# Cross-attention, shared gated MLP and top-2 mixture of sixteen experts

A Trainium2 kernel in raw Bass, and a series of changes to it. Each change is traced through the code, then its result is given.

The kernel runs blocks in turn: setup, attention over 32 batches, a token block over eight chunks of four batches, sixteen experts, and a combine block. In the token block VectorE normalises rows, routes each token to two experts and adds the shared MLP's result into m.x. In the same block TensorE multiplies into PSUM, ScalarE applies activations and copies, and GpSimd scatters rows to DRAM by indirect DMA. The loops are software-pipelined: step c leads chunk c and trails chunk c - 1, and the expert block alternates two sets of buffers. Counting semaphores order the engines, most waits in the loops computed from the batch, chunk or expert number. GpSimd's one-element carrier in the expert block is written between two waits and is read by nobody.

## The inputs

The reference program's inputs, by name, type and shape:

~~~text
x: float32 [32, 100, 256]
ctx_1024: float32 [32, 361, 256]
g_xattn: float32 [1]
g_ffn: float32 [1]
L0_xattn_Wq: float32 [256, 256]
L0_xattn_Wk: float32 [256, 256]
L0_xattn_Wv: float32 [256, 256]
L0_xattn_Wo: float32 [256, 256]
L0_xattn_g_pre: float32 [256]
L0_xattn_b_pre: float32 [256]
L0_xattn_g_ln: float32 [256]
L0_xattn_b_ln: float32 [256]
L0_ffn_router_w: float32 [256, 16]
L0_ffn_router_b: float32 [16]
L0_ffn_w_gate: float32 [16, 256, 352]
L0_ffn_w_up: float32 [16, 256, 352]
L0_ffn_w_down: float32 [16, 352, 256]
L0_ffn_sw_gate: float32 [256, 352]
L0_ffn_sw_up: float32 [256, 352]
L0_ffn_sw_down: float32 [352, 256]
~~~

## The kernel

This version passes the check below. Parts that the changes do not touch are left out, as marked.

~~~python
import concourse.bass as bass
from concourse import mybir
from contextlib import ExitStack
F32 = mybir.dt.float32
BF16 = mybir.dt.bfloat16
U32 = mybir.dt.uint32
ALU = mybir.AluOpType
ACT = mybir.ActivationFunctionType
X = mybir.AxisListType.X
B, LQ, LK, D = 32, 100, 361, 256
H, DH = 16, 16
KH = D // 128
HH = H // KH
KT = 3
KN = [121, 120, 120]
KOFF = [0, 121, 241]
EPS = 1e-5
TEMP = 16.0
CLIP = 10000.0 * TEMP
BOUND = 0.99 * CLIP
SHARE = 8
FAR = 1e6
E, F, CAP = 16, 352, 500
FN = [128, 128, 96]
RT, RN = 4, 125
CB = 4
CN = CB * LQ
NC = B // CB
N = B * LQ
class Memory:
    pass
def setup(nc, ins, m):
# ... lines 33 to 47 left out
    with ExitStack() as ctx:
        def sb(name, shape, dt=F32):
            return ctx.enter_context(nc.sbuf_tensor(name, shape, dt))
        def sem(name):
            return ctx.enter_context(nc.semaphore(name))
# ... lines 53 to 64 left out
        np_ = ctx.enter_context(nc.psum_tensor("row_norm_psum", [128, 512], F32))
        op_ = ctx.enter_context(nc.psum_tensor("row_offset_psum", [128, 512], F32))
        block = ctx.enter_context(nc.Block())
        @block.sync
        def _(sp):
            for dst, src in loads:
                sp.dma_start(dst, src).then_inc(loaded, 16)
            sp.wait_ge(loaded, 16 * len(loads))
        @block.gpsimd
        def _(pool):
            nc.gpsimd.memset(m.ident[:, :], 0.0).then_inc(made, 1)
            nc.gpsimd.memset(m.headmask[:, :], 1.0).then_inc(made, 1)
            nc.gpsimd.memset(m.earlier[:, :], 1.0).then_inc(made, 1)
            nc.gpsimd.iota(m.expert_u[:, :], pattern=[[1, E]], base=0, channel_multiplier=0).then_inc(made, 1)
            nc.gpsimd.iota(m.token_u[:, :, :], pattern=[[N, 2], [LQ, B]], base=0, channel_multiplier=1
                           ).then_inc(made, 1)
            pool.wait_ge(made, 5)
            nc.gpsimd.affine_select(out=m.ident[:, :], in_=m.ident[:, :], compare_op=ALU.not_equal, fill=1.0,
                                    base=0, pattern=[[-1, 128]], channel_multiplier=1).then_inc(masks, 1)
            nc.gpsimd.affine_select(out=m.headmask[:, :], in_=m.headmask[:, :], compare_op=ALU.is_ge, fill=0.0,
                                    base=0, pattern=[[-DH, HH]], channel_multiplier=1).then_inc(masks, 1)
            nc.gpsimd.affine_select(out=m.earlier[:, :], in_=m.earlier[:, :], compare_op=ALU.is_ge, fill=0.0,
                                    base=-1, pattern=[[1, LQ]], channel_multiplier=-1).then_inc(masks, 1)
            pool.wait_ge(masks, 3)
            nc.gpsimd.affine_select(out=m.headmask[:, :], in_=m.headmask[:, :], compare_op=ALU.is_ge, fill=0.0,
                                    base=DH - 1, pattern=[[DH, HH]], channel_multiplier=-1).then_inc(masks, 1)
        @block.vector
        def _(dve):
# ... lines 93 to 134 left out
            dve.wait_ge(bound_step, 6)
            nc.vector.tensor_scalar(inside[:, :], largest[:, :], BOUND * BOUND, None, ALU.is_lt).then_inc(bound_step, 1)
            dve.wait_ge(bound_step, 7)
            nc.vector.tensor_copy(m.inside[:, :], inside[:, :])
        @block.tensor
        def _(pe):
            pe.wait_ge(squared, 2)
            for i, w in enumerate((m.wq, m.wk)):
                cols = slice(i * D, (i + 1) * D)
                for k in range(KH):
                    nc.tensor.matmul(np_[0:1, cols], m.ones[:, 0:1], wsq[i][:, k, :], start=k == 0, stop=k == KH - 1)
                for k in range(KH):
                    last = nc.tensor.matmul(op_[0:1, cols], m.gb_pre[:, 1, k:k + 1], w[:, k, :],
                                            start=k == 0, stop=k == KH - 1)
            last.then_inc(summed, 1)
        @block.scalar
        def _(act):
            act.wait_ge(loaded, 16 * len(loads))
            nc.scalar.activation(m.tanh[:, :], m.gates[:, :], ACT.Tanh)
def attention(nc, ins, m):
    OT, OP = 24, 27
    RING = 10 + H + 2
    with ExitStack() as ctx:
        def sb(name, shape, dt=F32):
            return ctx.enter_context(nc.sbuf_tensor(name, shape, dt))
        def pair(name, shape, dt=F32):
            return [sb(f"{name}{s}", shape, dt) for s in range(2)]
        def sem(name):
            return ctx.enter_context(nc.semaphore(name))
# ... lines 164 to 206 left out
        scores = ctx.enter_context(nc.psum_tensor("scores", [128, 4, 512], F32))
        ring = [ctx.enter_context(nc.psum_tensor(f"ring{s}", [128, 512], F32)) for s in range(2)]
        ob = ctx.enter_context(nc.psum_tensor("o_bank", [128, 512], F32))
        db = ctx.enter_context(nc.psum_tensor("den_bank", [128, 512], F32))
# ... lines 211 to 251 left out
        BETWEEN = [("score", 3, 2), ("score", 3, 3), ("sum", 2, 0), ("sum", 2, 1),
# ... lines 253 to 255 left out
        CLIP_AT = {i + 1 - (i + 11 > OT): u for i, (kind, u, part) in enumerate(BETWEEN)
                   if kind == "score" and part == 3}
        def at(h):
            return 10 + h + (10 + h >= OT)
# ... lines 260 to 275 left out
        with nc.Block() as block:
            @block.sync
            def _(sp):
                def load(b, s, use):
                    sp.dma_start(raw[s][0:120, :, :],
                                 ins["ctx"][bass.ds(b, 1), 0:360, :].rearrange("o (p t) d -> p (o t) d", t=KT)
                                 ).then_inc(raw_loaded[s], 16)
                    sp.dma_start(raw[s][120:121, 0, :],
                                 ins["ctx"][bass.ds(b, 1), 360:361, :].rearrange("o p d -> p (o d)")
                                 ).then_inc(raw_loaded[s], 16)
                load(0, 0, 0)
                load(1, 1, 0)
                for e in range(E):
                    sp.dma_start(ins["xg"][e * CAP:(e + 1) * CAP, :].rearrange("(p t) d -> p t d", t=RT),
                                 m.zeros[0:RN, :, :]).then_inc(xg_zeroed, 16)
                for c in range(2 * NC):
                    sp.dma_start(ins["yt"][c * CN:(c + 1) * CN, :].rearrange("(p t) d -> p t d", t=CB),
                                 m.zeros[0:LQ, 0:CB, 0:D]).then_inc(yt_zeroed, 16)
                for b in range(2, 4):
                    sp.wait_ge(filled[1], nth(b - 2, 5))
                    load(b, b % 2, 1)
                with sp.Fori(2, B // 2) as it:
                    for s in range(2):
                        sp.wait_ge(filled[1], nth(it * 2 + s - 2, 5))
                        load(it * 2 + s, s, it)
                sp.wait_ge(xg_zeroed, 16 * E)
                sp.wait_ge(yt_zeroed, 16 * 2 * NC)
            @block.gpsimd
            def _(pool):
                def rstd(b, s):
                    pool.wait_ge(stats_done, b + 1)
                    nc.gpsimd.tensor_tensor(var[s][:, :], m.mv[s][:, :, 1], m.eps[:, 0:KT + 1], ALU.add
                                            ).then_inc(rstd_step, 1)
                    pool.wait_ge(rstd_step, 2 * b + 1)
                    nc.gpsimd.tensor_tensor(rs[s][:, :], var[s][:, :], m.minus_half[:, 0:KT + 1],
                                            ALU.pow).then_inc(rstd_step, 1)
                def rstd_again(b, s):
                    pool.wait_ge(stats2_done, b + 1)
                    nc.gpsimd.tensor_tensor(var2[s][:, :], mv2[s][:, 1:2], m.eps[0:LQ, 0:1], ALU.add
                                            ).then_inc(rstd2_step, 1)
                    pool.wait_ge(rstd2_step, 2 * b + 1)
                    nc.gpsimd.tensor_tensor(rs2[s][:, :], var2[s][:, :], m.minus_half[0:LQ, 0:1],
                                            ALU.pow).then_inc(rstd2_step, 1)
                def q_blocks(b, s, src, dst):
                    if src is qh:
                        pool.wait_ge(qh_done, b + 1)
                    else:
                        pool.wait_ge(emptied[1], nth(b, 3))
                    for k in range(KH):
                        last = nc.gpsimd.tensor_tensor(
# ... lines 326 to 328 left out
                def max_diagonal(b, s, k):
                    pool.wait_ge(mneg_done, 2 * b + k + 1)
                    nc.gpsimd.tensor_tensor(
                        mdiag[s][:, HH * k:HH * (k + 1), :],
# ... lines 333 to 342 left out
                def step(b, s, prev, this, following, after):
                    if following:
                        q_blocks(b + 1, 1 - s, qh, qbh[1 - s])
                    if prev:
                        o_rstd(b - 1, 1 - s)
                    if after:
                        rstd(b + 2, s)
                    if following:
                        q_blocks(b + 1, 1 - s, ql, qbl[1 - s])
                    if after:
                        rstd_again(b + 2, s)
                    if following:
                        for k in range(KH):
                            max_diagonal(b + 1, 1 - s, k)
# ... lines 357 to 362 left out
                def after_wait(semaphore, count):
                    dve.wait_ge(semaphore, count)
                    nc.vector.memset(carrier_v[:, :], 0.0)
# ... lines 366 to 501 left out
            def _(act):
                def evacuate(b, pos, dst, src, then=None):
                    act.wait_ge(filled[pos % 2], nth(b, pos))
                    nc.scalar.activation(dst, src, ACT.Copy).then_inc(then or emptied[pos % 2], 1)
                def exps(b, u):
                    k, t = u // KT, u % KT
# ... lines 508 to 526 left out
                def step(b, s, prev, this, following, after):
                    n = 1 - s
                    if this:
                        exps(b, 0)
                        exps(b, 1)
                    if following:
                        if not (isinstance(b, int) and b == -1):
                            act.wait_ge(qb_done, 2 * b + 2)
                        evacuate(b + 1, 3, qh[:, :, :].rearrange("p k q -> p (k q)"), ring[1][:, 0:KH * LQ], qh_done)
                        evacuate(b + 1, 4, cT[:, 0, :], ring[0][:, 0:LK])
                    if prev:
                        take_o(b - 1, n)
                    if following:
                        evacuate(b + 1, 5, cT[:, 1, :], ring[1][:, 0:LK])
                        evacuate(b + 1, 6, kh[n][:, 0, :], ring[0][:, 0:LK], kh_done)
                    if this:
                        exps(b, 2)
                    if following:
                        evacuate(b + 1, 7, kh[n][:, 1, :], ring[1][:, 0:LK], kh_done)
                        evacuate(b + 1, 8, v[n][0:KN[0], 0, :], ring[0][0:KN[0], 0:D])
                        evacuate(b + 1, 9, v[n][0:KN[1], 1:3, :].rearrange("p t d -> p (t d)"),
                                 ring[1][0:KN[1], 0:2 * D])
                    if this:
                        exps(b, 3)
                        exps(b, 4)
                    if prev:
                        evacuate(b + 1, OT, olT[:, :, :].rearrange("p k q -> p (k q)"), ring[OT % 2][:, 0:KH * LQ])
                    if this:
                        exps(b, 5)
                    if prev:
                        evacuate(b + 1, OP, batch(m.proj, b - 1), ring[OP % 2][0:LQ, 0:D])
                        nc.scalar.activation(batch(m.h2, b - 1), ol[n][:, :], ACT.Copy).then_inc(ol_kept, 1)
                    if after:
                        normalise(b + 2, s)
# ... lines 561 to 737 left out
def mlp_weights(nc, ctx, name):
    return (ctx.enter_context(nc.sbuf_tensor(f"{name}_gate", [128, KH, F], F32)),
            ctx.enter_context(nc.sbuf_tensor(f"{name}_up", [128, KH, F], F32)),
            ctx.enter_context(nc.sbuf_tensor(f"{name}_down", [128, len(FN), D], F32)))
def tokens(nc, ins, m):
    NF = len(FN)
    with ExitStack() as ctx:
        def sb(name, shape, dt=F32):
            return ctx.enter_context(nc.sbuf_tensor(name, shape, dt))
        def pair(name, shape, dt=F32):
            return [sb(f"{name}{s}", shape, dt) for s in range(2)]
        def psum(name, shape):
            return ctx.enter_context(nc.psum_tensor(name, shape, F32))
        def sem(name):
            return ctx.enter_context(nc.semaphore(name))
# ... lines 753 to 779 left out
        far = sb("far", [LQ, 2, CB])
        inverse = sb("exp_sum_inv", [LQ, CB])
        den, den_eps, den_inv = (sb(f"weight_sum{n}", [LQ, CB]) for n in ("", "_eps", "_inv"))
        wn = sb("weight_norm", [LQ, 2, CB])
        wg, wu, wd = mlp_weights(nc, ctx, "shared")
        sg = pair("shared_silu", [128, CN])
        hid = sb("shared_hidden", [128, NF, CN])
        gp = [psum(f"gate_psum{s}", [128, 512]) for s in range(2)]
        up = [psum(f"up_psum{s}", [128, 512]) for s in range(2)]
        dn = psum("down_psum", [128, 2, D])
        tp = [psum(f"hT_psum{k}", [128, 512]) for k in range(KH)]
        pp = psum("positions_psum", [128, 512])
        lpart, ppart = tp[0][0:LQ, CN:CN + CB * E], pp[0:LQ, 0:CB * E]
        w_loaded = sem("shared_loaded")
        gelu_done, y_done, x1_done = sem("gelu_done"), sem("y_done"), sem("x1_done")
        bn_done, stats_done, rstd_step = sem("h_bn_done"), sem("h_stats_done"), sem("h_rstd_step")
        h_done, base_done, h_kept = sem("h_done"), sem("base_done"), sem("h_kept")
        t_done, t_emptied, logits_done = sem("h_t_done"), sem("h_t_emptied"), sem("logits_done")
        r, below_done, exp_done = sem("route_step"), sem("below_max_done"), sem("router_exp_done")
# ... lines 799 to 802 left out
        def batches(t, c):
            return t[:, bass.ds(c * CB, CB), 0:D]
        def batch(t, c, j):
            return t[:, bass.ds(c * CB + j, 1), 0:D].rearrange("p o d -> p (o d)")
        def over_chunks(eng, step):
            for c in range(2):
                step(c, c % 2, True, c > 0)
            with eng.Fori(1, NC // 2 - 1) as it:
                for s in range(2):
                    step(it * 2 + s, s, True, True)
            for c in range(NC - 2, NC + 1):
                step(c, c % 2, c < NC, True)
        def after_first(c, n=1):
            return not (isinstance(c, int) and c < n)
        with nc.Block() as block:
            @block.sync
            def _(sp):
                load_mlp(sp, (wg, wu, wd), ins["sw_gate"], ins["sw_up"], ins["sw_down"], w_loaded)
                sp.wait_ge(w_loaded, 16 * MLP_LOADS)
            @block.vector
            def _(dve):
                def statistics(c, s):
                    dve.wait_ge(y_done, c + 1)
                    nc.vector.scalar_tensor_tensor(batches(m.x, c), y[s][:, :, :], m.tanh[0:LQ, 0:1],
                                                   batches(m.x, c), ALU.mult, ALU.add).then_inc(x1_done, 1)
                    dve.wait_ge(x1_done, c + 1)
                    nc.vector.memset(carrier[:, :], 0.0)
# ... lines 830 to 846 left out
                def base(c, s):
                    dve.wait_ge(h_done, c + 1)
                    nc.vector.scalar_tensor_tensor(batches(m.x, c), h[s][:, :, :], m.tanh[0:LQ, 1:2],
                                                   batches(m.x, c), ALU.mult, ALU.add).then_inc(base_done, 1)
                def wide(t):
                    return t.unsqueeze(2).to_broadcast([LQ, CB, E])
                STEPS = 19
                def then(c, i, ins_, carry=False):
                    ins_.then_inc(r, 1)
                    dve.wait_ge(r, STEPS * c + i)
                    if carry:
                        nc.vector.memset(carrier[:, :], 0.0)
                def below_max(c):
                    dve.wait_ge(logits_done, c + 1)
                    then(c, 1, nc.vector.tensor_tensor(lg[:, :, :], lpart.rearrange("p (j e) -> p j e", e=E),
                                                       m.br[:, :].unsqueeze(1).to_broadcast([LQ, CB, E]), ALU.add))
                    then(c, 2, nc.vector.reduce_max(top[:, :], lg[:, :, :], axis=X))
                    nc.vector.tensor_tensor(below[:, :, :], lg[:, :, :], wide(top[:, :]), ALU.subtract
                                            ).then_inc(below_done, 1)
                def choose(c):
                    dve.wait_ge(exp_done, c + 1)
                    then(c, 3, nc.vector.reduce_sum(total[:, :], ex[:, :, :], axis=X))
                    then(c, 4, nc.vector.reciprocal(inverse[:, :], total[:, :]))
                    then(c, 5, nc.vector.tensor_tensor(pr[:, :, :], ex[:, :, :], wide(inverse[:, :]), ALU.mult), True)
                    for j in range(CB):
                        last = nc.vector.max(v8[:, j, :], pr[:, j, :])
                    then(c, 6, last, True)
                    for j in range(CB):
                        last = nc.vector.max_index(i8[:, j, :], v8[:, j, :], pr[:, j, :])
                    then(c, 7, last)
                    then(c, 8, nc.vector.tensor_copy(idx[:, :, :], i8[:, :, 0:2].rearrange("p b k -> p k b")))
                    for k in range(2):
                        last = nc.vector.tensor_tensor(oh[:, k, :, :], wide(idx[:, k, :]),
# ... lines 880 to 884 left out
                def place(c, s):
# ... lines 886 to 899 left out
                    nc.vector.tensor_tensor(m.scatter_at[:, :, bass.ds(c * CB, CB)], slot[:, :, :], far[:, :, :],
                                            ALU.add).then_inc(routed, 1)
                    then(c, 15, nc.vector.tensor_tensor(den[:, :], v8[:, :, 0], v8[:, :, 1], ALU.add))
                    then(c, 16, nc.vector.tensor_scalar(den_eps[:, :], den[:, :], 1e-9, None, ALU.add))
# ... lines 904 to 907 left out
                    then(c, 19, nc.vector.scalar_tensor_tensor(m.weight[:, :, bass.ds(c * CB, CB)], wn[:, :, :],
                                                               m.tanh[0:LQ, 1:2], within[:, :, :],
                                                               ALU.mult, ALU.mult))
                def hidden(c, s, f):
                    n = NF * c + f
                    dve.wait_ge(silu_done, n + 1)
                    if f == 0 and after_first(c):
                        dve.wait_ge(down_done, 2 * c)
                    q = (f + s) % 2
                    nc.vector.tensor_tensor(hid[0:FN[f], f, :], sg[q][0:FN[f], :], up[q][0:FN[f], 0:CN],
                                            ALU.mult).then_inc(hid_done, 1)
                def add(c, i):
                    dve.wait_ge(down_done, 2 * c + i + 1)
                    rows = m.x[:, bass.ds(c * CB + 2 * i, 2), :]
                    nc.vector.scalar_tensor_tensor(rows, dn[0:LQ, :, :], m.tanh[0:LQ, 1:2], rows,
                                                   ALU.mult, ALU.add).then_inc(added, 1)
                def step(c, s, lead, trail):
                    t = 1 - s
                    if trail:
                        below_max(c - 1)
                    if lead:
                        statistics(c, s)
                    if trail:
                        hidden(c - 1, t, 0)
                    if lead:
                        normalise(c, s)
                    if trail:
                        choose(c - 1)
                        hidden(c - 1, t, 1)
                        hidden(c - 1, t, 2)
                    if lead:
                        base(c, s)
                    if trail:
                        add(c - 1, 0)
                        place(c - 1, t)
                        add(c - 1, 1)
                nc.vector.memset(run[0][:, :], 0.0)
                nc.vector.memset(run_b[:, :], 0.0)
                over_chunks(dve, step)
            @block.gpsimd
            def _(pool):
                def residual(c, s):
                    pool.wait_ge(gelu_done, c + 1)
                    if after_first(c, 2):
                        pool.wait_ge(x1_done, c - 1)
                    nc.gpsimd.tensor_tensor(y[s][:, :, :], ge[s][:, :, :], batches(m.h2, c), ALU.add
                                            ).then_inc(y_done, 1)
                def rstd(c, s):
                    pool.wait_ge(stats_done, c + 1)
                    nc.gpsimd.tensor_tensor(var[s][:, :], mv[s][:, :, 1], m.eps[0:LQ, 0:CB], ALU.add
                                            ).then_inc(rstd_step, 1)
                    pool.wait_ge(rstd_step, 2 * c + 1)
                    nc.gpsimd.tensor_tensor(rs[s][:, :], var[s][:, :], m.minus_half[0:LQ, 0:CB],
                                            ALU.pow).then_inc(rstd_step, 1)
                def scatter(c):
                    pool.wait_ge(routed, c + 1)
                    pool.wait_ge(h_kept, c + 1)
                    for k, src in enumerate((m.h2, m.proj)):
                        for b in range(c * CB, (c + 1) * CB):
                            nc.gpsimd.indirect_dma_start(
                                out=ins["xg"],
                                out_offset=bass.IndirectOffsetOnAxis(ap=m.scatter_at[:, k, b:b + 1], axis=0),
                                in_=src[:, b, :], in_offset=None, bounds_check=E * CAP - 1, oob_is_err=False
                            ).then_inc(scattered, 16)
                residual(0, 0)
                for c in range(NC + 2):
                    if c < NC:
                        rstd(c, c % 2)
                    if c > 1:
                        scatter(c - 2)
                    if c + 1 < NC:
                        residual(c + 1, (c + 1) % 2)
                pool.wait_ge(scattered, 16 * 2 * B)
            @block.tensor
            def _(pe):
                pe.wait_ge(w_loaded, 16 * MLP_LOADS)
                def transposes(c, s):
                    pe.wait_ge(h_done, c + 1)
# ... lines 986 to 992 left out
                def logits(c, s):
                    pe.wait_ge(t_emptied, 2 * c + 2)
                    for j in range(CB):
                        for k in range(KH):
                            last = nc.tensor.matmul(lpart[:, j * E:(j + 1) * E], hT[s][:, k, j * LQ:(j + 1) * LQ],
                                                    m.wr[:, k, :], start=k == 0, stop=k == KH - 1)
                    last.then_inc(logits_done, 1)
                def positions(c):
# ... lines 1001 to 1007 left out
                    nc.tensor.matmul(ppart, m.ones_b[0:LQ, 0:LQ],
                                     run_b[:, :].unsqueeze(1).to_broadcast([LQ, CB, E]),
                                     start=False, stop=True).then_inc(counted, 1)
                def gate_up(c, s, f):
                    n = NF * c + f
                    q = (f + s) % 2
                    if not (isinstance(c, int) and n < 2):
                        pe.wait_ge(hid_done, n - 1)
                    for w, bank in ((wg, gp[q]), (wu, up[q])):
                        for k in range(KH):
                            last = nc.tensor.matmul(bank[0:FN[f], 0:CN], w[:, k, 128 * f:128 * f + FN[f]],
                                                    hT[s][:, k, :], start=k == 0, stop=k == KH - 1)
                    last.then_inc(gu_done, 1)
                def down(c, i):
                    if i == 0:
                        pe.wait_ge(hid_done, NF * (c + 1))
                    if i or after_first(c):
                        pe.wait_ge(added, 2 * c + i)
                    for j in range(2):
                        for f in range(NF):
                            rows = slice((2 * i + j) * LQ, (2 * i + j + 1) * LQ)
                            last = nc.tensor.matmul(dn[0:LQ, j, :], hid[0:FN[f], f, rows],
                                                    wd[0:FN[f], f, :], start=f == 0, stop=f == NF - 1)
                    last.then_inc(down_done, 1)
                def step(c, s, lead, trail):
                    t = 1 - s
                    if trail:
                        for f in range(NF):
                            gate_up(c - 1, t, f)
                    if lead:
                        transposes(c, s)
                    if trail:
                        down(c - 1, 0)
                        positions(c - 1)
                    if lead:
                        logits(c, s)
                    if trail:
                        down(c - 1, 1)
                over_chunks(pe, step)
            @block.scalar
            def _(act):
                def gelu(c, s):
                    if after_first(c, 2):
                        act.wait_ge(y_done, c - 1)
                    nc.scalar.activation(ge[s][:, :, :], batches(m.proj, c), ACT.Gelu).then_inc(gelu_done, 1)
                def silu(c, s, f):
                    n = NF * c + f
                    q = (f + s) % 2
                    act.wait_ge(gu_done, n + 1)
                    if not (isinstance(c, int) and n < 2):
                        act.wait_ge(hid_done, n - 1)
                    nc.scalar.activation(sg[q][0:FN[f], :], gp[q][0:FN[f], 0:CN], ACT.Silu).then_inc(silu_done, 1)
                def take(c, s):
                    act.wait_ge(t_done, c + 1)
                    for k in range(KH):
                        nc.scalar.activation(hT[s][:, k, :], tp[k][:, 0:CN], ACT.Copy).then_inc(t_emptied, 1)
                def keep(c, s):
                    act.wait_ge(h_done, c + 1)
                    for k, dst in enumerate((m.h2, m.proj)):
                        nc.scalar.activation(batches(dst, c), h[s][:, :, :], ACT.Copy)
                        last = nc.scalar.activation(dst[:, bass.ds(c * CB, CB), D], m.token[0:LQ, k, bass.ds(c * CB, CB)],
                                                    ACT.Copy)
                    last.then_inc(h_kept, 1)
                def step(c, s, lead, trail):
                    t = 1 - s
                    if trail:
                        act.wait_ge(below_done, c)
                        nc.scalar.activation(ex[:, :, :], below[:, :, :], ACT.Exp).then_inc(exp_done, 1)
                        for f in range(NF):
                            silu(c - 1, t, f)
                    if lead:
                        take(c, s)
                    if not isinstance(c, int) or c + 1 < NC:
                        gelu(c + 1, t)
                    if lead:
                        keep(c, s)
                gelu(0, 0)
                over_chunks(act, step)
MLP_LOADS = 4
def load_mlp(sp, weights, gate, up, down, loaded):
    wg, wu, wd = weights
    sp.dma_start(wg[:, :, :], gate.rearrange("(k p) f -> p k f", p=128)).then_inc(loaded, 16)
    sp.dma_start(wu[:, :, :], up.rearrange("(k p) f -> p k f", p=128)).then_inc(loaded, 16)
    sp.dma_start(wd[:, 0:2, :], down[0:256, :].rearrange("(k p) d -> p k d", p=128)).then_inc(loaded, 16)
    sp.dma_start(wd[0:FN[2], 2, :], down[256:F, :]).then_inc(loaded, 16)
def experts(nc, ins, m):
    NF = len(FN)
    with ExitStack() as ctx:
        def sb(name, shape, dt=F32):
            return ctx.enter_context(nc.sbuf_tensor(name, shape, dt))
        def pair(name, shape, dt=F32):
            return [sb(f"{name}{s}", shape, dt) for s in range(2)]
        def sem(name):
            return ctx.enter_context(nc.semaphore(name))
        w = [mlp_weights(nc, ctx, f"expert{s}") for s in range(2)]
        rows = pair("rows", [RN, RT, D + 1])
        at_f = pair("output_row", [RN, RT], U32)
        xT = pair("rows_T", [128, KH, CAP])
        sg = pair("expert_silu", [128, CAP])
        hid = pair("expert_hidden", [128, NF, CAP])
        y = pair("y", [RN, RT, D])
        carrier = sb("expert_carrier", [1, 1])
        gp = [ctx.enter_context(nc.psum_tensor(f"expert_gate_psum{s}", [128, 512], F32)) for s in range(2)]
        up = [ctx.enter_context(nc.psum_tensor(f"expert_up_psum{s}", [128, 512], F32)) for s in range(2)]
        dn = [ctx.enter_context(nc.psum_tensor(f"expert_down_psum{s}", [128, 2, D], F32)) for s in range(2)]
        tp = [ctx.enter_context(nc.psum_tensor(f"rowsT_psum{k}", [128, 512], F32)) for k in range(KH)]
        loaded = [sem(f"weights_loaded{s}") for s in range(2)]
        rows_loaded = [sem(f"rows_loaded{s}") for s in range(2)]
# ... lines 1116 to 1120 left out
        def over_experts(eng, step):
            for e in range(4):
                step(e, e % 2, e // 2)
            with eng.Fori(2, E // 2) as it:
                for s in range(2):
                    step(it * 2 + s, s, it)
        def new(e):
            return isinstance(e, int) and e < 2
        with nc.Block() as block:
            @block.sync
            def _(sp):
                def load(e, s, use):
                    if not new(e):
                        sp.wait_ge(numbered, e - 1)
                        sp.wait_ge(down_done, 2 * e - 2)
                    sp.dma_start(rows[s][:, :, :],
                                 ins["xg"][bass.ds(e * CAP, CAP), :].rearrange("(p t) d -> p t d", t=RT)
                                 ).then_inc(rows_loaded[s], 16)
                    load_mlp(sp, w[s], ins["w_gate"][bass.ds(e, 1), :, :].rearrange("o d f -> (o d) f"),
                             ins["w_up"][bass.ds(e, 1), :, :].rearrange("o d f -> (o d) f"),
                             ins["w_down"][bass.ds(e, 1), :, :].rearrange("o f d -> (o f) d"), loaded[s])
                over_experts(sp, load)
            @block.gpsimd
            def _(pool):
                def numbers(e, s, use):
                    pool.wait_ge(rows_loaded[s], use * 16 + 16)
                    if not new(e):
                        nc.gpsimd.tensor_tensor(carrier[:, :], m.eps[0:1, 0:1], m.eps[0:1, 0:1], ALU.add)
                        pool.wait_ge(scattered[s], use * (16 * RT))
                    nc.gpsimd.tensor_copy(at_f[s][:, :], rows[s][:, :, D]).then_inc(numbered, 1)
                def scatter(e, s, use):
                    for t in range(RT):
                        if t % 2 == 0:
                            pool.wait_ge(y_done[t // 2], e + 1)
                        if t == 0:
                            pool.wait_ge(numbered, e + 1)
                        nc.gpsimd.indirect_dma_start(
                            out=ins["yt"], out_offset=bass.IndirectOffsetOnAxis(ap=at_f[s][:, t:t + 1], axis=0),
                            in_=y[s][:, t, :], in_offset=None, bounds_check=2 * N - 1, oob_is_err=False
                        ).then_inc(scattered[s], 16)
                def step(e, s, use):
                    if not (isinstance(e, int) and e == 0):
                        scatter(e - 1, 1 - s, use if s else use - 1)
                    numbers(e, s, use)
                over_experts(pool, step)
                scatter(E - 1, 1, E // 2 - 1)
                for s in range(2):
                    pool.wait_ge(scattered[s], 16 * RT * (E // 2))
            @block.tensor
            def _(pe):
                def transposes(e, s, use):
                    pe.wait_ge(rows_loaded[s], use * 16 + 16)
                    for k in range(KH):
                        if not (isinstance(e, int) and e == 0):
                            pe.wait_ge(t_emptied, 2 * e - 1 + k)
                        for t in range(RT):
                            last = nc.tensor.transpose(tp[k][:, t * RN:(t + 1) * RN],
                                                       rows[s][:, t, k * 128:(k + 1) * 128], m.ident[0:RN, 0:RN])
                        last.then_inc(t_done, 1)
                def gate_up(e, s, use):
                    pe.wait_ge(loaded[s], use * (16 * MLP_LOADS) + 16 * MLP_LOADS)
                    pe.wait_ge(t_emptied, 2 * e + 2)
                    for f in range(NF):
                        n = NF * e + f
                        q = (f + s) % 2
                        if not (isinstance(e, int) and n < 2):
                            pe.wait_ge(hid_done, n - 1)
                        for wt, bank in ((w[s][0], gp[q]), (w[s][1], up[q])):
                            for k in range(KH):
                                last = nc.tensor.matmul(bank[0:FN[f], 0:CAP], wt[:, k, 128 * f:128 * f + FN[f]],
                                                        xT[s][:, k, :], start=k == 0, stop=k == KH - 1)
                        last.then_inc(gu_done, 1)
                def down(e, s):
                    pe.wait_ge(hid_done, NF * e + NF)
                    for i in range(2):
                        if not (isinstance(e, int) and e == 0):
                            pe.wait_ge(y_done[i], e)
                        for j in range(2):
                            t = 2 * i + j
                            for f in range(NF):
                                last = nc.tensor.matmul(dn[i][0:RN, j, :], hid[s][0:FN[f], f, t * RN:(t + 1) * RN],
                                                        w[s][2][0:FN[f], f, :], start=f == 0, stop=f == NF - 1)
                        last.then_inc(down_done, 1)
                def step(e, s, use):
                    transposes(e, s, use)
                    if not (isinstance(e, int) and e == 0):
                        down(e - 1, 1 - s)
                    gate_up(e, s, use)
                over_experts(pe, step)
                down(E - 1, 1)
            @block.scalar
            def _(act):
                def step(e, s, use):
                    for k in range(KH):
                        act.wait_ge(t_done, 2 * e + k + 1)
                        if not new(e):
                            act.wait_ge(gu_done, NF * e - NF)
                        nc.scalar.activation(xT[s][:, k, :], tp[k][:, 0:CAP], ACT.Copy).then_inc(t_emptied, 1)
                    for f in range(NF):
                        n = NF * e + f
                        q = (f + s) % 2
                        act.wait_ge(gu_done, n + 1)
                        if not (isinstance(e, int) and n < 2):
                            act.wait_ge(hid_done, n - 1)
                        nc.scalar.activation(sg[q][0:FN[f], :], gp[q][0:FN[f], 0:CAP], ACT.Silu).then_inc(silu_done, 1)
                over_experts(act, step)
            @block.vector
            def _(dve):
                def take_y(e, s, use):
                    for i in range(2):
                        dve.wait_ge(down_done, 2 * e + i + 1)
                        if not (isinstance(e, int) and e < 2):
                            dve.wait_ge(scattered[s], (16 * RT) * use)
                        nc.vector.tensor_copy(y[s][:, 2 * i:2 * i + 2, :], dn[i][0:RN, :, :]).then_inc(y_done[i], 1)
                def step(e, s, use):
                    if not (isinstance(e, int) and e == 0):
                        take_y(e - 1, 1 - s, use if s else use - 1)
                    for f in range(NF):
                        n = NF * e + f
                        q = (f + s) % 2
                        dve.wait_ge(silu_done, n + 1)
                        if not new(e) and f == 0:
                            dve.wait_ge(down_done, 2 * e - 2)
                        nc.vector.tensor_tensor(hid[s][0:FN[f], f, :], sg[q][0:FN[f], :], up[q][0:FN[f], 0:CAP],
                                                ALU.mult).then_inc(hid_done, 1)
                over_experts(dve, step)
                take_y(E - 1, 1, E // 2 - 1)
def combine(nc, ins, m, out):
    with ExitStack() as ctx:
        def sem(name):
            return ctx.enter_context(nc.semaphore(name))
        yb = [[ctx.enter_context(nc.sbuf_tensor(f"outputs{k}_{c}", [LQ, CB, D], F32)) for k in range(2)]
# ... lines 1253 to 1255 left out
        with nc.Block() as block:
            @block.sync
            def _(sp):
                for c in range(NC):
                    for k in range(2):
                        sp.dma_start(yb[c][k][:, :, :],
                                     ins["yt"][k * N + c * CN:k * N + (c + 1) * CN, :].rearrange("(b t) d -> t b d", t=LQ)
                                     ).then_inc(loaded[c][k], 16)
            @block.vector
            def _(dve):
                for c in range(NC):
                    for k, done in enumerate((first_added, added)):
                        dve.wait_ge(loaded[c][k], 16)
                        if k:
                            dve.wait_ge(first_added, c + 1)
                        for b in range(c * CB, (c + 1) * CB):
                            last = nc.vector.scalar_tensor_tensor(m.x[:, b, :], yb[c][k][:, b % CB, :],
                                                                  m.weight[:, k, b:b + 1], m.x[:, b, :],
                                                                  ALU.mult, ALU.add)
                        last.then_inc(done, 1)
            @block.scalar
            def _(act):
                for c in range(NC):
                    act.wait_ge(added, c + 1)
                    act.dma_start(out[c * CB:(c + 1) * CB, :, :].rearrange("b t d -> t b d"),
                                  m.x[:, c * CB:(c + 1) * CB, :]).then_inc(stored, 16)
                act.wait_ge(stored, 16 * NC)
def build(nc, ins, out):
    with ExitStack() as ctx:
        def sb(name, shape, dt=F32):
            return ctx.enter_context(nc.sbuf_tensor(name, shape, dt))
# ... lines 1287 to 1313 left out
def kernel(**inputs):
# ... lines 1315 to 1330 left out
    for name, a in given.items():
        a = np.ascontiguousarray(a)
        arrays[f"in_{name}"] = a
        aps[name] = nc.dram_tensor(f"in_{name}", a.shape, mybir.dt.from_np(a.dtype), kind="ExternalInput").ap()
    aps["xg"] = nc.dram_tensor("expert_rows", (E * CAP, D + 1), F32, kind="Internal").ap()
    aps["yt"] = nc.dram_tensor("expert_outputs", (2 * N, D), F32, kind="Internal").ap()
    out = nc.dram_tensor("out", (B, LQ, D), F32, kind="ExternalOutput").ap()
# ... lines 1338 to 1340 left out
~~~

## The check

Each version is built for the chip and then run in the instruction-level simulator with its race detector on. The run must end, and the outputs must be finite and agree with the reference within bounds. A version can fail by a data race (a PSUM bank conflict among them), a semaphore race, a deadlock, NaN or inf, wrong values, a read of memory that it has not written, or a refusal by the build. The simulator fills memory that was never written with NaN and refuses most reads of bytes that still belong to an earlier tile.

## Change 1, to the kernel above

~~~diff
--- before.py
+++ after.py
@@ -1106,7 +1106,7 @@
         sg = pair("expert_silu", [128, CAP])
         hid = pair("expert_hidden", [128, NF, CAP])
         y = pair("y", [RN, RT, D])
-        carrier = sb("expert_carrier", [1, 1])
+        carrier = sb("expert_carrier", [1, 5])
         gp = [ctx.enter_context(nc.psum_tensor(f"expert_gate_psum{s}", [128, 512], F32)) for s in range(2)]
         up = [ctx.enter_context(nc.psum_tensor(f"expert_up_psum{s}", [128, 512], F32)) for s in range(2)]
         dn = [ctx.enter_context(nc.psum_tensor(f"expert_down_psum{s}", [128, 2, D], F32)) for s in range(2)]
@@ -1142,18 +1142,20 @@
                 over_experts(sp, load)
             @block.gpsimd
             def _(pool):
+                def after_wait(i, semaphore, count):
+                    pool.wait_ge(semaphore, count)
+                    nc.gpsimd.tensor_tensor(carrier[:, i:i + 1], m.eps[0:1, 0:1], m.eps[0:1, 0:1], ALU.add)
                 def numbers(e, s, use):
-                    pool.wait_ge(rows_loaded[s], use * 16 + 16)
+                    after_wait(0, rows_loaded[s], use * 16 + 16)
                     if not new(e):
-                        nc.gpsimd.tensor_tensor(carrier[:, :], m.eps[0:1, 0:1], m.eps[0:1, 0:1], ALU.add)
-                        pool.wait_ge(scattered[s], use * (16 * RT))
+                        after_wait(1, scattered[s], use * (16 * RT))
                     nc.gpsimd.tensor_copy(at_f[s][:, :], rows[s][:, :, D]).then_inc(numbered, 1)
                 def scatter(e, s, use):
                     for t in range(RT):
                         if t % 2 == 0:
-                            pool.wait_ge(y_done[t // 2], e + 1)
+                            after_wait(2 + t // 2, y_done[t // 2], e + 1)
                         if t == 0:
-                            pool.wait_ge(numbered, e + 1)
+                            after_wait(4, numbered, e + 1)
                         nc.gpsimd.indirect_dma_start(
                             out=ins["yt"], out_offset=bass.IndirectOffsetOnAxis(ap=at_f[s][:, t:t + 1], axis=0),
                             in_=y[s][:, t, :], in_offset=None, bounds_check=2 * N - 1, oob_is_err=False
~~~

The change widens carrier to five columns and gives the expert block's GpSimd engine a helper, after_wait, that follows each wait with a small add into one column. Two things are to be checked: whether each write of a carrier column is ordered behind the previous write of that column, and whether the waits on y_done and numbered still cover every indirect_dma_start that reads y and at_f.

On GpSimd, `numbers(0, 0, 0)` writes column 0 and then copies at_f, which raises numbered to 1. scatter for expert 0 writes column 2 under y_done[0] >= 1, column 4 under numbered >= 1, and column 3. numbers for expert 1 writes column 0 and raises numbered to 2.

scatter for expert 1 opens with `after_wait(2 + t // 2, y_done[t // 2], e + 1)`, column 2 again, ahead of its own wait for numbered >= 2. The only GpSimd increment waited for so far is numbered at 1, from a copy issued before the first column-2 write. y_done[0] >= 2 leads back through take_y, down and the load of expert 2, which asks of GpSimd no more than numbered >= 1. The two writes of column 2 are unordered.

The DMA waits keep their places: t = 0 stands behind y_done[0] and numbered, t = 2 behind y_done[1]. The fault is a data race on carrier. A chip would not suffer, since nothing reads carrier and one Q7 core serves its partition.

Verdict: it fails with a data race.

Result: the version failed with a data race.

~~~text
RaceCondition: Single-core race (core 0)
WRITE(expert_carrier) without proper synchronization with prior op WRITE(expert_carrier) which is Pool instruction #489, but this WRITE is only synchronized with Pool instructions through #488.
Prior Instruction I-7432 :  PL TensorTensor wait:S[y_done0]>=1 out=[dt.float32@expert_carrier_set+2:[[5, 1], [1, 1]]] in=[dt.float32@eps_set:[[8, 1], [1, 1]], dt.float32@eps_set:[[8, 1], [1, 1]]] op=AluOpType.add 
Current Instruction I-7453 :  PL TensorTensor wait:S[y_done0]>=2 out=[dt.float32@expert_carrier_set+2:[[5, 1], [1, 1]]] in=[dt.float32@eps_set:[[8, 1], [1, 1]], dt.float32@eps_set:[[8, 1], [1, 1]]] op=AluOpType.add 
~~~

## Change 2, to the kernel above

~~~diff
--- before.py
+++ after.py
@@ -851,11 +851,9 @@
                 def wide(t):
                     return t.unsqueeze(2).to_broadcast([LQ, CB, E])
                 STEPS = 19
-                def then(c, i, ins_, carry=False):
+                def then(c, i, ins_):
                     ins_.then_inc(r, 1)
                     dve.wait_ge(r, STEPS * c + i)
-                    if carry:
-                        nc.vector.memset(carrier[:, :], 0.0)
                 def below_max(c):
                     dve.wait_ge(logits_done, c + 1)
                     then(c, 1, nc.vector.tensor_tensor(lg[:, :, :], lpart.rearrange("p (j e) -> p j e", e=E),
@@ -867,10 +865,10 @@
                     dve.wait_ge(exp_done, c + 1)
                     then(c, 3, nc.vector.reduce_sum(total[:, :], ex[:, :, :], axis=X))
                     then(c, 4, nc.vector.reciprocal(inverse[:, :], total[:, :]))
-                    then(c, 5, nc.vector.tensor_tensor(pr[:, :, :], ex[:, :, :], wide(inverse[:, :]), ALU.mult), True)
+                    then(c, 5, nc.vector.tensor_tensor(pr[:, :, :], ex[:, :, :], wide(inverse[:, :]), ALU.mult))
                     for j in range(CB):
                         last = nc.vector.max(v8[:, j, :], pr[:, j, :])
-                    then(c, 6, last, True)
+                    then(c, 6, last)
                     for j in range(CB):
                         last = nc.vector.max_index(i8[:, j, :], v8[:, j, :], pr[:, j, :])
                     then(c, 7, last)
@@ -923,24 +921,23 @@
                                                    ALU.mult, ALU.add).then_inc(added, 1)
                 def step(c, s, lead, trail):
                     t = 1 - s
-                    if trail:
-                        below_max(c - 1)
                     if lead:
                         statistics(c, s)
                     if trail:
+                        below_max(c - 1)
                         hidden(c - 1, t, 0)
                     if lead:
                         normalise(c, s)
                     if trail:
                         choose(c - 1)
                         hidden(c - 1, t, 1)
-                        hidden(c - 1, t, 2)
                     if lead:
                         base(c, s)
                     if trail:
-                        add(c - 1, 0)
+                        hidden(c - 1, t, 2)
                         place(c - 1, t)
-                        add(c - 1, 1)
+                        for i in range(2):
+                            add(c - 1, i)
                 nc.vector.memset(run[0][:, :], 0.0)
                 nc.vector.memset(run_b[:, :], 0.0)
                 over_chunks(dve, step)
@@ -973,10 +970,10 @@
                 for c in range(NC + 2):
                     if c < NC:
                         rstd(c, c % 2)
+                    if c + 1 < NC:
+                        residual(c + 1, (c + 1) % 2)
                     if c > 1:
                         scatter(c - 2)
-                    if c + 1 < NC:
-                        residual(c + 1, (c + 1) % 2)
                 pool.wait_ge(scattered, 16 * 2 * B)
             @block.tensor
             def _(pe):
@@ -1071,15 +1068,16 @@
                 def step(c, s, lead, trail):
                     t = 1 - s
                     if trail:
+                        silu(c - 1, t, 0)
                         act.wait_ge(below_done, c)
                         nc.scalar.activation(ex[:, :, :], below[:, :, :], ACT.Exp).then_inc(exp_done, 1)
-                        for f in range(NF):
-                            silu(c - 1, t, f)
+                    if not isinstance(c, int) or c + 1 < NC:
+                        gelu(c + 1, t)
+                    if trail:
+                        silu(c - 1, t, 1)
+                        silu(c - 1, t, 2)
                     if lead:
                         take(c, s)
-                    if not isinstance(c, int) or c + 1 < NC:
-                        gelu(c + 1, t)
-                    if lead:
                         keep(c, s)
                 gelu(0, 0)
                 over_chunks(act, step)
@@ -1145,7 +1143,7 @@
                 def numbers(e, s, use):
                     pool.wait_ge(rows_loaded[s], use * 16 + 16)
                     if not new(e):
-                        nc.gpsimd.tensor_tensor(carrier[:, :], m.eps[0:1, 0:1], m.eps[0:1, 0:1], ALU.add)
+                        nc.gpsimd.memset(carrier[:, :], 0.0)
                         pool.wait_ge(scattered[s], use * (16 * RT))
                     nc.gpsimd.tensor_copy(at_f[s][:, :], rows[s][:, :, D]).then_inc(numbered, 1)
                 def scatter(e, s, use):
~~~

The change drops the carrier memsets from then, reorders the token block's steps on the Vector, Scalar and GpSimd engines, and fills the expert carrier by memset. Two things are to be checked: whether the waits on silu_done, exp_done, y_done and down_done can all be met in the new orders, and whether every nc.vector.max and max_index is ordered behind the writes of pr and v8 it reads.

Take step c with u = c - 1. statistics(c, s) waits for y_done c + 1 from residual(c), which GpSimd reaches one iteration earlier, on a gelu from ScalarE's step c - 1. below_max(u) waits for logits(u) of PE's step c - 1, and its below_done frees the Exp, so exp_done reaches c for choose(u). silu(u, t, 0) needs gate_up(u, t, 0), the first work of PE's step c, and both wait for hid_done 3u - 1, from VectorE's step c - 1. hidden(u, t, 0) asks for down_done 2u, from down(u - 1, 1) of PE's step c - 1. gelu(c + 1, t) needs y_done c, from residual(c - 1). gate_up(u, t, 2) needs hid_done 3u + 1, from hidden(u, t, 0). Then hid_done 3u + 3 frees down(u, 0), down_done 2u + 1 frees add(u, 0), and added 2u + 1 frees down(u, 1) and so add(u, 1). down(u, 1) also stands behind logits(c), which needs take(c), and ScalarE reaches that after silu(u, t, 2). None of these waits needs later work of its own engine.

`dve.wait_ge(r, STEPS * c + i)` still follows each increment. In choose(u) the first max stands behind r >= 19u + 5, set by the write of pr; the first max_index stands behind 19u + 6, set by the fourth max. The PSUM page of the Trainium skill calls VectorE's queue strict FIFO, so the wait also holds the three behind it.

Verdict: it passes the check.

Result: the version passed the check.

## Change 3, on top of change 2

~~~diff
--- before.py
+++ after.py
@@ -786,10 +786,9 @@
         hid = sb("shared_hidden", [128, NF, CN])
         gp = [psum(f"gate_psum{s}", [128, 512]) for s in range(2)]
         up = [psum(f"up_psum{s}", [128, 512]) for s in range(2)]
-        dn = psum("down_psum", [128, 2, D])
+        dn = [psum(f"down_psum{s}", [128, 2, D]) for s in range(2)]
         tp = [psum(f"hT_psum{k}", [128, 512]) for k in range(KH)]
-        pp = psum("positions_psum", [128, 512])
-        lpart, ppart = tp[0][0:LQ, CN:CN + CB * E], pp[0:LQ, 0:CB * E]
+        lpart, ppart = tp[0][0:LQ, CN:CN + CB * E], tp[1][0:LQ, CN:CN + CB * E]
         w_loaded = sem("shared_loaded")
         gelu_done, y_done, x1_done = sem("gelu_done"), sem("y_done"), sem("x1_done")
         bn_done, stats_done, rstd_step = sem("h_bn_done"), sem("h_stats_done"), sem("h_rstd_step")
@@ -917,7 +916,7 @@
                 def add(c, i):
                     dve.wait_ge(down_done, 2 * c + i + 1)
                     rows = m.x[:, bass.ds(c * CB + 2 * i, 2), :]
-                    nc.vector.scalar_tensor_tensor(rows, dn[0:LQ, :, :], m.tanh[0:LQ, 1:2], rows,
+                    nc.vector.scalar_tensor_tensor(rows, dn[i][0:LQ, :, :], m.tanh[0:LQ, 1:2], rows,
                                                    ALU.mult, ALU.add).then_inc(added, 1)
                 def step(c, s, lead, trail):
                     t = 1 - s
@@ -1015,17 +1014,17 @@
                             last = nc.tensor.matmul(bank[0:FN[f], 0:CN], w[:, k, 128 * f:128 * f + FN[f]],
                                                     hT[s][:, k, :], start=k == 0, stop=k == KH - 1)
                     last.then_inc(gu_done, 1)
-                def down(c, i):
-                    if i == 0:
-                        pe.wait_ge(hid_done, NF * (c + 1))
-                    if i or after_first(c):
-                        pe.wait_ge(added, 2 * c + i)
-                    for j in range(2):
-                        for f in range(NF):
-                            rows = slice((2 * i + j) * LQ, (2 * i + j + 1) * LQ)
-                            last = nc.tensor.matmul(dn[0:LQ, j, :], hid[0:FN[f], f, rows],
-                                                    wd[0:FN[f], f, :], start=f == 0, stop=f == NF - 1)
-                    last.then_inc(down_done, 1)
+                def down(c):
+                    pe.wait_ge(hid_done, NF * (c + 1))
+                    for i in range(2):
+                        if after_first(c):
+                            pe.wait_ge(added, 2 * c + i - 1)
+                        for j in range(2):
+                            for f in range(NF):
+                                rows = slice((2 * i + j) * LQ, (2 * i + j + 1) * LQ)
+                                last = nc.tensor.matmul(dn[i][0:LQ, j, :], hid[0:FN[f], f, rows],
+                                                        wd[0:FN[f], f, :], start=f == 0, stop=f == NF - 1)
+                        last.then_inc(down_done, 1)
                 def step(c, s, lead, trail):
                     t = 1 - s
                     if trail:
@@ -1034,12 +1033,10 @@
                     if lead:
                         transposes(c, s)
                     if trail:
-                        down(c - 1, 0)
                         positions(c - 1)
+                        down(c - 1)
                     if lead:
                         logits(c, s)
-                    if trail:
-                        down(c - 1, 1)
                 over_chunks(pe, step)
             @block.scalar
             def _(act):
~~~

The change splits dn into two PSUM tensors, merges both halves of down into one call after positions, and moves ppart from its own bank into tp[1]. Two things are to be checked: whether positions writes ppart only when no other engine is accessing the bank of tp[1], and whether the wait for added at 2 * c + i - 1 covers the earlier read of dn[i].

`tp[1][0:LQ, CN:CN + CB * E]` places ppart in columns 400 to 463 of a 512-column bank whose columns 0 to 399 hold the transposed rows. In PE's step(c) the order is transposes(c, s), positions(c - 1), down(c - 1), logits(c, s). ScalarE's take(c, s) waits with `act.wait_ge(t_done, c + 1)`, which the transposes satisfy, and then copies tp[0] and tp[1].

ScalarE's earlier waits in the step are on gu_done, hid_done, below_done and y_done; positions raises counted, which take does not ask for. logits waits for t_emptied before it writes lpart, but it stands behind positions. At c = 1, positions(0) can be writing tp[1] on partitions 0 to 99 while take(1, 1) reads its partitions 0 to 127.

For dn, add(c - 1, i) raises added to 2(c - 1) + i + 1 = 2c + i - 1, exactly the count waited for, so that place holds. The PSUM page of the Trainium skill states that such a write and read in one bank and quadrant collide even on disjoint columns, so the unordered pair fails.

Verdict: it fails with a data race.

Result: the version failed with a data race.

~~~text
PsumBankConflict: PSUM bank conflict (core 0): Activation READ(hT_psum1) and the earlier PE WRITE(hT_psum1) both use PSUM bank 7, partitions 0-31, and nothing orders them: the earlier instruction is PE instruction #4721 and engine Activation is only synchronized with PE instructions through #4716. Two engines may not access one 2048-byte PSUM bank within the same 32-partition quadrant at the same time, reads included and whether or not their bytes overlap (here partitions 0-99 on PE and 0-127 on Activation): the bank is one single-ported RAM per partition and the hardware does not arbitrate. On trn2 the NEFF runs to completion and NRT reports TRAINIUM_NC_ERROR_TYPE_PSUM_COLLISION (NRT_EXEC_COMPLETED_WITH_ERR, code 1004), a colliding read can return corrupted data and a colliding Activation or DVE write is mostly dropped; measured for every pairing of a PE write, an Activation read or write and a DVE read or write in one block, clean across quadrants and across banks. Order the two with a semaphore wait, or put them on different banks. (neuron-cc's scheduler fences such pairs, in a pass concourse does not run; Tile serializes the accesses to each PSUM bank.)
[cut]
~~~
